# A change to a kernel

A Trainium2 kernel in raw Bass. Each change is traced through the code before it is run; then its result is given, and at the end why.

## The inputs

From the reference program:

~~~python
kernel_name = 'mk_gnn_preln_d4_gnn_r32_513a4c'
~~~

The reference program's inputs, by name, type and shape:

~~~text
x: float32 [3125, 128]
src: int32 [53125]
dst: int32 [53125]
edge_attr_128: float32 [53125, 128]
L0_gnn_Wq_w: float32 [128, 128]
L0_gnn_Wq_b: float32 [128]
L0_gnn_Wk_w: float32 [128, 128]
L0_gnn_Wk_b: float32 [128]
L0_gnn_Wv_w: float32 [128, 128]
L0_gnn_Wv_b: float32 [128]
L0_gnn_We_w: float32 [128, 128]
L0_gnn_We_b: float32 [128]
L0_gnn_a_w: float32 [1, 128]
L0_gnn_a_b: float32 [1]
L1_gnn_W: float32 [3, 128, 128]
L1_gnn_a_src: float32 [3, 128]
L1_gnn_a_dst: float32 [3, 128]
L1_gnn_b: float32 [3, 128]
L2_gnn_high_atts: float32 [1, 128]
L2_gnn_diff_atts: float32 [1, 128]
L3_gnn_W1: float32 [3, 128, 128]
L3_gnn_b1: float32 [3, 128]
L3_gnn_gamma: float32 [3, 128]
L3_gnn_beta: float32 [3, 128]
L3_gnn_bn_mean: float32 [3, 128]
L3_gnn_bn_var: float32 [3, 128]
L3_gnn_W2: float32 [3, 128, 128]
L3_gnn_b2: float32 [3, 128]
~~~

## The kernel

This version passes the check below. Parts that the changes do not touch are left out, as marked.

~~~python
import numpy as np
import concourse.bass as bass
from concourse import mybir
from contextlib import ExitStack
fp32 = mybir.dt.float32
bf16 = mybir.dt.bfloat16
fp16 = mybir.dt.float16
i32 = mybir.dt.int32
ALU = mybir.AluOpType
ACT = mybir.ActivationFunctionType
AX = mybir.AxisListType
N = 3125
E = 53125
D = 128
P = 128
NB = -(-N // P)
NP = NB * P
FULL = N // P
REST = N - FULL * P
GB = 5
NG = NB // GB
# ... lines 22 to 32 left out
SLOTS = 3
SLOPE = 0.2
EPS = 1e-5
# ... lines 36 to 39 left out
def build(nc, T, out, stop=99):
    ctx = ExitStack()
    with ctx:
        stage_sems = []
        def sem(name):
            stage_sems.append(nc.alloc_semaphore(name=name))
            return stage_sems[-1]
        def end_stage():
            nc.clear_and_free_semaphores(stage_sems)
            nc.all_engine_barrier()
            stage_sems.clear()
        def sb(scope, name, shape, dt):
            return scope.enter_context(nc.sbuf_tensor(name, shape, dt))
# ... lines 53 to 56 left out
        k_parts = nc.dram_tensor("k_parts", (NP, 3, D), bf16, kind="Internal").ap()
# ... lines 58 to 60 left out
        counts = sb(ctx, "counts", [P, NB, NP], bf16)
        ident = sb(ctx, "ident", [P, P], fp32)
        identb = sb(ctx, "identb", [P, P], bf16)
        scores = sb(ctx, "scores", [P, ET], fp32)
        class Chain:
            def __init__(self, name, engine):
                self.sem, self.engine, self.n = sem(name), engine, 0
            def __call__(self, ins):
                self.n += 1
                ins.then_inc(self.sem, 1)
                self.engine.wait_ge(self.sem, self.n)
                return ins
        def node_view(table):
            return table.rearrange("(b p) d -> p b d", p=P)
# ... lines 75 to 90 stand in the diff
                hN = sb(s, "t_h", [P, NB, D], fp32)
                st = sb(s, "t_st", [P, 4, NB], fp32)
                wraw = sb(s, "t_wraw", [P, 3, D], fp32)
                wT = sb(s, "t_wT", [P, 3, D], fp32)
                brow = sb(s, "t_brow", [P, 4, D], fp32)
# ... lines 96 to 107 stand in the diff
                    @block.sync
                    def _(sp):
                        sp.wait_ge(pad_zero, 1)
                        load_x(sp, xN, x_in)
                        for k, w in enumerate(("L0_gnn_Wq_w", "L0_gnn_Wk_w", "L0_gnn_Wv_w")):
                            sp.dma_start(wraw[:, k, :], T[w]).then_inc(w_in, 16)
                        for k, b in enumerate(("L0_gnn_Wq_b", "L0_gnn_Wk_b", "L0_gnn_Wv_b", "L0_gnn_We_b")):
                            sp.dma_start(brow[:, k, :], T[b].unsqueeze(0).broadcast_to([P, D])).then_inc(w_in, 16)
# ... lines 116 to 125 stand in the diff
                        pool.wait_ge(made, 1)
                        nc.gpsimd.affine_select(out=ident[:, :], in_=ident[:, :], compare_op=ALU.not_equal, fill=1.0,
# ... lines 128 to 138 stand in the diff
                            act.wait_ge(tr, GB * (g + 1))
                            if g:
                                act.wait_ge(mm, GB * g)
                            nc.scalar.activation(hT[:, :], pT[:, 0:CHUNK], ACT.Copy).then_inc(tr_sb, 1)
# ... lines 143 to 168 stand in the diff
                        pe.wait_ge(w_in, 16 * 7)
# ... lines 170 to 176 stand in the diff
                            for k in range(GB):
                                nc.tensor.transpose(pT[:, k * P:(k + 1) * P], hN[:, g * GB + k, :], ident[:, :]).then_inc(tr, 1)
                            pe.wait_ge(tr_sb, g + 1)
                            if g:
                                pe.wait_ge(q_sb, g)
                            for k in range(GB):
                                nc.tensor.matmul(pQ[:, k, 0:3 * D], hT[:, k * P:(k + 1) * P],
                                                 wT[:, :, :].rearrange("p t d -> p (t d)"), start=True, stop=True).then_inc(mm, 1)
        def edges():
            HB = [(0, 9), (9, 18), (18, NB)]
            QT = CT_TILES // 2
            QW = QT * P
            NT = NSUP * CT_TILES
            IN_INC = 16 * 4
            with ExitStack() as s:
# ... lines 192 to 227 left out
                S = {n: sem(f"e_{n}") for n in names}
                in_ready = [sem(f"e_in_ready{p}") for p in range(2)]
                q_ready = [sem(f"e_q_ready{p}") for p in range(4)]
                k_ready = [sem(f"e_k_ready{p}") for p in range(4)]
# ... lines 232 to 238 left out
                with nc.Block() as block:
                    @block.sync
                    def _(sp):
                        sp.wait_ge(S["pad"], 2)
                        for name, to in (("src", src_i), ("dst", dst_i)):
# ... lines 244 to 247 left out
                            sp.dma_start(to[rows:rows + 1, full, 0:left], v[m + rows * CT_TILES:E].unsqueeze(0)).then_inc(S["idx_in"], 16)
                        sp.dma_start(win_i[:, :], T["dst"][0:full * SUPER + 1:SUPER].unsqueeze(0).broadcast_to([P, NSUP]),
                                     allow_slow_non_contiguous=True).then_inc(S["idx_in"], 16)
                        sp.dma_start(weT[:, :], T["L0_gnn_We_w"]).then_inc(S["w_in"], 16)
                        sp.dma_start(a_row[:, :], T["L0_gnn_a_w"].broadcast_to([P, D])).then_inc(S["w_in"], 16)
                        sp.dma_start(a_bias[:, :], T["L0_gnn_a_b"].unsqueeze(0).broadcast_to([P, 1])).then_inc(S["w_in"], 16)
                        def load_window(i, par):
                            at = sp.value_load(win_i[0:1, bass.ds(i, 1)], min_val=0, max_val=NP - WIN)
                            sp.dma_start(k_win[0:WIN, par, :, :], k_parts[bass.ds(at, WIN), :, :]).then_inc(in_ready[par], 16)
                        def load(i, par):
# ... lines 258 to 260 left out
                            sp.dma_start(dst_row[0:WIN, par, :], T["dst"][bass.ds(i * SUPER, SUPER)].unsqueeze(0).broadcast_to([WIN, SUPER])
                                         ).then_inc(in_ready[par], 16)
                            load_window(i, par)
                        def load_tail(i, par):
# ... lines 265 to 268 left out
                            sp.dma_start(e_in[rows:rows + 1, par, 0:left, :], e_rows[m + rows * CT_TILES:E, :].unsqueeze(0)).then_inc(in_ready[par], 16)
                            sp.dma_start(dst_row[0:WIN, par, 0:TAIL], T["dst"][m:E].unsqueeze(0).broadcast_to([WIN, TAIL])).then_inc(in_ready[par], 16)
# ... lines 271 to 325 left out
                    def _(act):
# ... lines 327 to 331 left out
                        with act.Fori(0, NSUP // 2) as h:
                            for n in range(4):
# ... lines 334 to 337 left out
                                if q == 1:
# ... lines 339 to 341 left out
                                    for a, (b0, b1) in enumerate(HB):
                                        ins = nc.scalar.activation(found[:, b0 * WIN:b1 * WIN], pC[:, a * 512:a * 512 + (b1 - b0) * WIN], ACT.Copy)
# ... lines 344 to 348 left out
                    def _(dve):
# ... lines 350 to 361 left out
                        step(nc.vector.tensor_tensor(key[:, :, :], key[:, :, :], lo[:, :, :], ALU.subtract))
# ... lines 363 to 374 left out
                        nc.vector.tensor_reduce(small[:, 0:1], dstf.rearrange("p s j -> p (s j)"), AX.X, ALU.max).then_inc(S["fl_r"], 1)
                        dve.wait_ge(S["fl_t"], 1)
                        nc.vector.tensor_reduce(small[0:1, 1:2], pS[0:1, 0:P], AX.X, ALU.max).then_inc(S["fl_r"], 1)
# ... lines 378 to 497 left out
        def general_counts(flag, iota, key, lo, src_i, dst_i, z, e_in, zeros, key_oh, lo_oh, small, pC, HB):
# ... lines 499 to 504 left out
            S = {n: sem(f"c_{n}") for n in ("made", "used", "zeroed", "stored", "own")}
# ... lines 506 to 508 left out
            with nc.Block() as block:
                @block.vector
                def _(dve):
                    with dve.If(dve.value_load(flag[0:1, 0:1], min_val=0, max_val=1) > 0):
# ... lines 513 to 523 left out
                        with dve.Fori(0, NP // GWIN) as w:
# ... lines 525 to 535 left out
                            with dve.Fori(0, GROUPS) as t:
# ... lines 537 to 540 left out
                                ins.then_inc(S["made"], 1)
# ... lines 542 to 547 left out
                def _(pe):
                    with pe.If(pe.value_load(flag[0:1, 0:1], min_val=0, max_val=1) > 0):
                        pe.wait_ge(S["zeroed"], 1)
                        pe.sem_inc(S["stored"], 1)
                        with pe.Fori(0, NP // GWIN) as w:
                            pe.wait_ge(S["stored"], w + 1)
                            for a, (b0, b1) in enumerate(HB):
                                nc.tensor.matmul(pC[:, a * 512:a * 512 + (b1 - b0) * GWIN], zero[:, 0:P], zero[:, 0:(b1 - b0) * GWIN], start=True, stop=False,
                                                 skip_group_check=True)
                            with pe.Fori(0, GROUPS) as t:
                                pe.wait_ge(S["made"], w * GROUPS + t + 1)
                                for n in range(SLOTS):
                                    for a, (b0, b1) in enumerate(HB):
                                        ins = nc.tensor.matmul(pC[:, a * 512:a * 512 + (b1 - b0) * GWIN], lo_oh[:, n, :],
                                                               key_oh[:, n, b0 * GWIN:b1 * GWIN], start=False, stop=True, skip_group_check=True)
                                ins.then_inc(S["used"], 1)
        def edge_softmax(hN):
            HC = 25
            LS = 5
            with ExitStack() as s:
# ... lines 568 to 591 left out
                idx_in, const, row_t, col_t = sem("s_idx_in"), sem("s_const"), sem("s_row_t"), sem("s_col_t")
                row_ready, rc_ready, c_ready = sem("s_row_ready"), sem("s_rc"), sem("s_c")
                hi_ready, lo_ready, hist = sem("s_hi_ready"), sem("s_lo_ready"), sem("s_hist")
                own, pad, zeroed, turned = sem("s_own"), sem("s_pad"), sem("s_zeroed"), sem("s_turned")
                step = Chain("s_dve", nc.vector)
                passes = [(0, "max"), (1, "max"), (0, "sum"), (1, "sum")]
                with nc.Block() as block:
                    @block.sync
                    def _(sp):
                        sp.wait_ge(pad, 1)
                        sp.dma_start(dst_i[0:EP, 1:ET + 1], T["dst"].rearrange("(p j) -> p j", p=EP)).then_inc(idx_in, 16)
                        sp.dma_start(dst_i[1:EP, 0:1], T["dst"][ET - 1:E - ET:ET].unsqueeze(1), allow_slow_non_contiguous=True).then_inc(idx_in, 16)
                        sp.dma_start(dst_i[0:EP - 1, ET + 1:ET + 2], T["dst"][ET:E:ET].unsqueeze(1), allow_slow_non_contiguous=True).then_inc(idx_in, 16)
                    @block.gpsimd
                    def _(pool):
# ... lines 607 to 610 left out
                        def weigh(i, par):
                            v = slice(0, EP)
                            pool.wait_ge(own, i + 1)
                            for k in range(3):
                                ins = nc.gpsimd.tensor_tensor(hi_al[v, par, :, k, :], hi_oh[v, par, :, :],
                                                              alpha[v, k, bass.ds(i * HC, HC)].unsqueeze(2).broadcast_to([EP, HC, NB]), ALU.mult)
# ... lines 617 to 623 left out
                    def _(dve):
# ... lines 625 to 630 left out
                        step(nc.vector.tensor_scalar(pen[v, :], link[v, :], BIG, BIG, ALU.mult, ALU.subtract))
                        step(nc.vector.tensor_reduce(col[v, 1:2], link[v, 0:ET], AX.X, ALU.min))
                        step(nc.vector.tensor_reduce(col[v, 2:3], link[v, 1:ET + 1], AX.X, ALU.min))
                        val = scores
                        for n, (back, kind) in enumerate(passes):
# ... lines 636 to 646 left out
                            nc.vector.tensor_scalar(col[v, 3:4], col[v, 3:4], BIG if kind == "max" else 1.0,
                                                    BIG if kind == "max" else 0.0, ALU.mult, ALU.subtract).then_inc(row_ready, 1)
# ... lines 649 to 660 left out
                            if n == 1:
                                step(nc.vector.tensor_tensor(fwd[v, :], fwd[v, :], bwd[v, :], ALU.max))
                                nc.vector.tensor_tensor(scores[v, :], scores[v, :], fwd[v, :], ALU.subtract).then_inc(c_ready, 1)
                                dve.wait_ge(c_ready, 2)
                        step(nc.vector.tensor_tensor(fwd[v, :], fwd[v, :], bwd[v, :], ALU.add))
                        step(nc.vector.tensor_tensor(fwd[v, :], fwd[v, :], scores[v, :], ALU.subtract))
                        step(nc.vector.reciprocal(bwd[v, :], fwd[v, :]))
                        step(nc.vector.tensor_tensor(fwd[v, :], scores[v, :], bwd[v, :], ALU.mult))
                        for k in range(3):
                            step(nc.vector.tensor_copy(alpha[v, k, :], fwd[v, :]))
                            if k < 2:
                                step(nc.vector.tensor_tensor(fwd[v, :], fwd[v, :], alpha[v, k, :], ALU.subtract))
                        step(nc.vector.tensor_scalar(dst_i[v, :], dst_i[v, :], P - 1, None, ALU.bitwise_and))
                        step(nc.vector.tensor_copy(lo[v, :], dst_i[v, 1:ET + 1]))
                        step(nc.vector.tensor_tensor(hi[v, :], dstF[v, 1:ET + 1], lo[v, :], ALU.subtract))
                        step(nc.vector.tensor_scalar(hi[v, :], hi[v, :], 1.0 / P, None, ALU.mult))
                        dve.wait_ge(const, 2)
                        def make_hi(i, par):
                            nc.vector.tensor_tensor(hi_oh[v, par, :, :], hi[v, bass.ds(i * HC, HC)].unsqueeze(2).broadcast_to([EP, HC, NB]),
                                                    iota25[v, :].unsqueeze(1).broadcast_to([EP, HC, NB]), ALU.is_equal).then_inc(own, 1)
# ... lines 681 to 720 left out
                                ins = nc.tensor.matmul(pN[0:3 * NB, 0:P], hi_al[v, par, j, :, :].rearrange("p k b -> p (k b)"),
                                                       lo_oh[v, (par * (HC // LS) + j // LS) % 2, j % LS, :], start=False, stop=True, skip_group_check=True)
                                if j % LS == LS - 1:
                                    ins.then_inc(hist, 1)
                        with pe.Fori(0, ET // HC // 2) as i:
                            products(i * 2, 0)
                            products(i * 2 + 1, 1)
                        products(ET // HC - 1, 0)
                        pe.wait_ge(own, ET // HC + 1)
                        nc.tensor.transpose(pX[:, 0:3 * NB], parts[:, :], ident[0:3 * NB, 0:3 * NB]).then_inc(turned, 1)
        def residual(tag, hN, first=False, last=False, loops=None):
            with ExitStack() as s:
                xN = sb(s, f"{tag}_x", [P, NB, D], fp32)
# ... lines 734 to 740 stand in the diff
                with nc.Block() as block:
                    @block.sync
                    def _(sp):
                        if first:
                            sp.wait_ge(pad, 1)
                            load_x(sp, xN, x_in)
                            sp.dma_start(vN[:, :, :], node_view(v_table)).then_inc(x_in, 16)
                        else:
                            sp.dma_start(xN[:, :, :], node_view(x_dram)).then_inc(x_in, 16)
                        sp.wait_ge(x_new, 1)
                        if last:
                            sp.dma_start(out[0:FULL * P, :].rearrange("(b p) d -> p b d", p=P), xN[:, 0:FULL, :]).then_inc(x_out, 16)
                            sp.dma_start(out[FULL * P:N, :], xN[0:REST, FULL, :]).then_inc(x_out, 16)
                            sp.wait_ge(x_out, 32)
                        else:
                            sp.dma_start(node_view(x_dram), xN[:, :, :]).then_inc(x_out, 16)
                            sp.wait_ge(x_out, 16)
# ... lines 758 to 765 stand in the diff
                            v = flat[:, 0:(NB - 1) * own_block].rearrange("p (b n) -> p b n", n=own_block)[:, :, 0:P]
                            nc.vector.tensor_tensor(v, v, identb[:, :].unsqueeze(1).broadcast_to([P, NB - 1, P]), loops)
                            v = flat[:, (NB - 1) * own_block:NB * NP]
                            nc.vector.tensor_tensor(v, v, identb[:, :], loops)
                        if first:
                            nc.vector.memset(xN[:, FULL, :], 0.0).then_inc(pad, 1)
                            dve.wait_ge(x_in, 48)
                            step(nc.vector.tensor_tensor(vN[:, :, :], vN[:, :, :], alpha_sum[:, :].unsqueeze(2).broadcast_to([P, NB, D]), ALU.mult))
                            add = vN
                        else:
                            dve.wait_ge(x_in, 16)
                            add = hN
# ... lines 778 to 785 stand in the diff
            step(nc.vector.tensor_reduce(rng[:, 0:1], logit, AX.X, ALU.max))
            step(nc.vector.tensor_scalar(neg, logit, -1.0, None, ALU.mult))
            nc.vector.tensor_reduce(rng[:, 1:2], neg, AX.X, ALU.max).then_inc(S["rng_r"], 1)
            dve.wait_ge(S["rng_t"], 1)
            nc.vector.tensor_reduce(rng[0:1, 2:4], pR[0:1, 0:2 * P].rearrange("p (t n) -> p t n", t=2), AX.X, ALU.max).then_inc(S["rng_s"], 1)
            dve.wait_ge(S["rng_b"], 1)
            step(nc.vector.tensor_copy(rng[:, 4:6], pR[:, 2 * P:2 * P + 2]))
            step(nc.vector.tensor_tensor(rng[:, 6:7], rng[:, 4:5], rng[:, 5:6], ALU.add))
            step(nc.vector.tensor_scalar(flag[:, :], rng[:, 6:7], SAFE_RANGE, None, ALU.is_gt))
            step(nc.vector.tensor_scalar(rng[:, 6:7], rng[:, 6:7], TINY, 2.0, ALU.max, ALU.mult))
            step(nc.vector.reciprocal(rng[:, 7:8], rng[:, 6:7]))
        def logit_range_pe(pe, rng, ones, S, pR):
            pe.wait_ge(S["rng_r"], 1)
            for t in range(2):
# ... lines 800 to 803 left out
        def gat(layer, hN):
            tag = f"g{layer}"
            wide = D + 2
            with ExitStack() as s:
# ... lines 808 to 832 left out
                S = {n: sem(f"{tag}_{n}") for n in ("w_in", "const", "w_tr", "w_sb", "wa", "wa_sb", "tr", "tr_sb", "lin", "lin_sb",
# ... lines 834 to 839 left out
                with nc.Block() as block:
                    @block.sync
                    def _(sp):
                        sp.dma_start(w_ext[:, 0:D], T["L1_gnn_W"][layer, :, :]).then_inc(S["w_in"], 16)
                        sp.dma_start(a_col[:, 0:1], T["L1_gnn_a_src"][layer, :].unsqueeze(1)).then_inc(S["w_in"], 16)
                        sp.dma_start(a_col[:, 1:2], T["L1_gnn_a_dst"][layer, :].unsqueeze(1)).then_inc(S["w_in"], 16)
                        sp.dma_start(b_row[:, :], T["L1_gnn_b"][layer, :].unsqueeze(0).broadcast_to([P, D])).then_inc(S["w_in"], 16)
# ... lines 847 to 852 left out
                    def _(act):
                        def copy_hT(g):
                            act.wait_ge(S["tr"], g + 1)
                            if g >= 2:
                                act.wait_ge(S["lin"], g - 1)
                            nc.scalar.activation(hT[:, g % 2, :], pR[:, g % 2, 0:CHUNK], ACT.Copy).then_inc(S["tr_sb"], 1)
                        copy_hT(0)
                        copy_hT(1)
                        act.wait_ge(S["w_tr"], 1)
                        nc.scalar.activation(wT, pO[:, 0:D], ACT.Copy).then_inc(S["w_sb"], 1)
# ... lines 863 to 867 left out
                    def _(dve):
# ... lines 869 to 879 left out
                        nc.vector.tensor_copy(amax[:, :], rng[:, 4:5].broadcast_to([P, NB]))
                    @block.tensor
                    def _(pe):
                        def turn(g):
                            if g >= 2:
                                pe.wait_ge(S["tr_sb"], g - 1)
                            for k in range(GB):
                                ins = nc.tensor.transpose(pR[:, g % 2, k * P:(k + 1) * P], hN[:, g * GB + k, :], ident[:, :])
                            ins.then_inc(S["tr"], 1)
# ... lines 889 to 891 left out
                        nc.tensor.transpose(pO[:, 0:D], w_ext[:, 0:D], ident[:, :]).then_inc(S["w_tr"], 1)
                        pe.wait_ge(S["w_sb"], 1)
                        nc.tensor.matmul(pO[:, 0:2], wT, a_col[:, :], start=True, stop=True).then_inc(S["wa"], 1)
                        pe.wait_ge(S["wa_sb"], 1)
                        for g in range(NG):
                            pe.wait_ge(S["tr_sb"], g + 1)
# ... lines 898 to 910 left out
                own_shift_weights(tag, hN, val, diag, e1, e2, al, al2, amax, m, R, z, rz, b_row, ones, flag, pR, pO)
                end_stage()
                one_shift_weights(tag, hN, val, diag, e1_slots, e2, r2, al, al2, m, R, z, rz, rng, b_row, ones, flag, pR, pO)
        def own_shift_weights(tag, hN, val, diag, e1, e2, al, al2, amax, m, R, z, rz, b_row, ones, flag, pR, pO):
            S = {n: sem(f"{tag}m_{n}") for n in ("diag", "r_ready", "e_ready", "m_done", "p_ready", "p_used", "o_free", "z_own", "relu")}
            step = Chain(f"{tag}m_dve", nc.vector)
            with nc.Block() as block:
                @block.scalar
                def _(act):
                    with act.If(act.value_load(flag[0:1, 0:1], min_val=0, max_val=1) > 0):
                        def exponentials(c, par):
                            for b in range(NB):
                                if b == 0:
                                    act.wait_ge(S["r_ready"], c + 1)
                                last = b - SLOTS + NB if b >= SLOTS else max(x for x in range(NB) if x % SLOTS == b % SLOTS)
                                act.wait_ge(S["p_used"], c * NB + last + 1)
# ... lines 927 to 934 left out
                def _(dve):
                    with dve.If(dve.value_load(flag[0:1, 0:1], min_val=0, max_val=1) > 0):
                        step(nc.vector.tensor_tensor(amax[:, :], amax[:, :], al[:, 1, :], ALU.add))
                        step(nc.vector.scalar_tensor_tensor(m[:, :], amax[:, :], SLOPE, amax[:, :], ALU.mult, ALU.max))
                        step(nc.vector.tensor_tensor(R[:, 0, 0:NB], al[:, 1, :], m[:, :], ALU.subtract))
                        step(nc.vector.scalar_tensor_tensor(R[:, 1, 0:NB], al[:, 1, :], SLOPE, m[:, :], ALU.mult, ALU.subtract))
                        dve.sem_inc(S["m_done"], 2)
                        def make_diag(c):
                            for t in range(2):
                                ins = nc.vector.tensor_tensor(diag[:, t, :, :], ident[:, :].unsqueeze(1).broadcast_to([P, GB, P]),
                                                              R[:, t, bass.ds(c * GB, GB)].unsqueeze(2).broadcast_to([P, GB, P]), ALU.mult)
                            ins.then_inc(S["diag"], 1)
                        def weights(c, b):
# ... lines 948 to 951 left out
                            nc.vector.scalar_tensor_tensor(v, v, CLAMP, counts[:, b, bass.ds(c * CHUNK, CHUNK)], ALU.min, ALU.mult).then_inc(S["p_ready"], 1)
                        def normalise(c):
                            dve.wait_ge(S["p_used"], c * NB + NB)
                            for k0, k1 in ((0, 3), (3, GB)):
                                o = pO[:, bank_of(k0, D + 1):bank_of(k0, D + 1) + (k1 - k0) * (D + 1)].rearrange("p (b w) -> p b w", w=D + 1)
                                ins = nc.vector.tensor_scalar(z[:, k0:k1].unsqueeze(2), o[:, :, D:D + 1], TINY, None, ALU.max)
# ... lines 958 to 961 left out
                            for k in range(GB):
                                o = pO[:, bank_of(k, D + 1):bank_of(k, D + 1) + D]
                                ins = nc.vector.scalar_tensor_tensor(hN[:, bass.ds((c - 1) * GB + k, 1), :].squeeze(1), o, rz[:, k:k + 1], b_row[:, :],
                                                                     ALU.mult, ALU.add)
                            ins.then_inc(S["o_free"], 1)
                        def relu(c):
                            v = hN[:, bass.ds((c - 1) * GB, GB), :]
# ... lines 969 to 1023 left out
        def one_shift_weights(tag, hN, val, diag, e1, e2, r2, al, al2, m, R, z, rz, rng, b_row, ones, flag, pR, pO):
            S = {n: sem(f"{tag}f_{n}") for n in ("args", "exps", "diag", "r_ready", "e_ready", "m_done", "p_dve", "p_pool", "p_used",
# ... lines 1026 to 1030 left out
            with nc.Block() as block:
                @block.scalar
                def _(act):
                    with ones_if(act):
# ... lines 1035 to 1046 left out
                        def second(c, par, first=False):
# ... lines 1048 to 1063 left out
                def _(pool):
                    with ones_if(pool):
                        def weigh(c):
                            for n, b in enumerate(ON_POOL):
                                pool.wait_ge(S["m_done"], c * NB + b + 3)
                                v = e1[GAT_SLOTS[b]]
                                nc.gpsimd.tensor_tensor(v, v, counts[:, b, bass.ds(c * CHUNK, CHUNK)], ALU.mult).then_inc(S["p_pool"], 1)
# ... lines 1071 to 1073 left out
                def _(dve):
                    with ones_if(dve):
# ... lines 1076 to 1079 left out
                        nc.vector.scalar_tensor_tensor(R[:, 1, 0:NB], al[:, 1, :], SLOPE, m[:, :], ALU.mult, ALU.subtract).then_inc(S["args"], 1)
# ... lines 1081 to 1092 left out
                        def weigh(c, b):
                            if b in ON_DVE:
                                dve.wait_ge(S["m_done"], c * NB + b + 3)
                                v = e1[GAT_SLOTS[b]]
                                nc.vector.tensor_tensor(v, v, counts[:, b, bass.ds(c * CHUNK, CHUNK)], ALU.mult).then_inc(S["p_dve"], 1)
                        def normalise(c):
                            dve.wait_ge(S["o_free"], c)
                            nc.vector.tensor_scalar(z[:, :].unsqueeze(2), sums[:, :, D:D + 1], TINY, None, ALU.max).then_inc(S["z_own"], 1)
# ... lines 1101 to 1167 left out
        def destination_maxima(tag, acc, ap, al, amax, rng, pR, flag):
            S = {n: sem(f"{tag}x_{n}") for n in ("own", "ready", "turned", "reduced")}
# ... lines 1170 to 1198 left out
        def local_attention(hN):
            tag = "l2"
            WD = D + 1
            with ExitStack() as s:
# ... lines 1203 to 1222 left out
                S = {n: sem(f"{tag}_{n}") for n in ("w_in", "const", "tanh", "rng_r", "rng_t", "rng_s", "rng_b")}
                step = Chain(f"{tag}_dve", nc.vector)
                a3 = space[:, 0:NP].rearrange("p (b d) -> p b d", b=NB)
                with nc.Block() as block:
                    @block.sync
                    def _(sp):
                        sp.dma_start(w_row[:, 0, :], T["L2_gnn_high_atts"].broadcast_to([P, D])).then_inc(S["w_in"], 16)
                        sp.dma_start(w_row[:, 1, :], T["L2_gnn_diff_atts"].broadcast_to([P, D])).then_inc(S["w_in"], 16)
# ... lines 1231 to 1235 left out
                    def _(act):
                        nc.scalar.activation(val[:, :, 0:D], hN[:, :, :], ACT.Tanh).then_inc(S["tanh"], 1)
# ... lines 1238 to 1253 left out
        def one_shift(hN, tag, val, parts, turn, fin, al, A, rng, flag, pTurn, pO):
            WD = D + 1
            U = NG
            S = {n: sem(f"{tag}f_{n}") for n in ("A", "w", "turned", "copied", "used", "read", "own", "done")}
            step = Chain(f"{tag}f_dve", nc.vector)
            with nc.Block() as block:
                @block.scalar
                def _(act):
                    with act.If(act.value_load(flag[0:1, 0:1], min_val=0, max_val=1) < 1):
# ... lines 1263 to 1272 left out
                        for g in range(NG):
                            act.wait_ge(S["done"], (g + 1) * GB)
# ... lines 1275 to 1277 left out
                def _(dve):
                    with dve.If(dve.value_load(flag[0:1, 0:1], min_val=0, max_val=1) < 1):
                        nc.vector.tensor_scalar(al[:, :], al[:, :], rng[:, 4:5], None, ALU.subtract).then_inc(S["A"], 1)
# ... lines 1281 to 1292 left out
                        def finish(b, par):
# ... lines 1294 to 1304 left out
                            dve.sem_inc(S["done"], 1)
# ... lines 1306 to 1340 left out
        def own_shifts(hN, tag, val, acc, e2, ones, al, ap, amax, rng, flag, pA, pB, pC, pO):
# ... lines 1342 to 1344 left out
            S = {n: sem(f"{tag}o_{n}") for n in ("acc_ready", "acc_t", "acc_m", "diag_ready", "r_ready", "e_ready", "p_ready", "p_used",
                                                  "o_free", "c_ready", "c_used", "tanh")}
            step = Chain(f"{tag}o_dve", nc.vector)
            with nc.Block() as block:
                @block.scalar
                def _(act):
                    with act.If(act.value_load(flag[0:1, 0:1], min_val=0, max_val=1) > 0):
                        act.sem_inc(S["e_ready"], 1)
                        act.sem_inc(S["tanh"], 1)
                        with act.Fori(0, NG) as c:
                            for b in range(NB):
                                if b == 0:
                                    act.wait_ge(S["r_ready"], c + 1)
                                last = b - SLOTS + NB if b >= SLOTS else max(x for x in range(NB) if x % SLOTS == b % SLOTS)
                                act.wait_ge(S["p_used"], c * NB + last + 1)
                                nc.scalar.activation(e1[:, b % SLOTS, :], pA[:, 0:CHUNK], ACT.Exp, bias=al[:, b:b + 1]).then_inc(S["e_ready"], 1)
                            act.wait_ge(S["o_free"], c + 2)
                            nc.scalar.activation(hN[:, bass.ds(c * GB, GB), :], e2[:, :].rearrange("p (b d) -> p b d", b=GB), ACT.Tanh).then_inc(S["tanh"], 1)
                @block.vector
                def _(dve):
                    with dve.If(dve.value_load(flag[0:1, 0:1], min_val=0, max_val=1) > 0):
# ... lines 1366 to 1386 left out
                        with dve.Fori(0, NG) as c:
                            nc.vector.tensor_tensor(diag, ident[:, :].unsqueeze(1).broadcast_to([P, GB, P]),
                                                    amax[:, bass.ds(c * GB, GB)].unsqueeze(2).broadcast_to([P, GB, P]), ALU.mult).then_inc(S["diag_ready"], 1)
# ... lines 1390 to 1396 left out
                            for k0, k1 in ((0, 3), (3, GB)):
                                o = pO[:, bank_of(k0, D + 1):bank_of(k0, D + 1) + (k1 - k0) * (D + 1)].rearrange("p (b w) -> p b w", w=D + 1)
                                nc.vector.tensor_scalar(z[:, k0:k1].unsqueeze(2), o[:, :, D:D + 1], TINY, None, ALU.max).then_inc(S["acc_m"], 1)
# ... lines 1400 to 1445 left out
        def gin(hN):
# ... lines 1447 to 1450 left out
            with ExitStack() as s:
# ... lines 1452 to 1459 left out
                rest = z[:, :].rearrange("p (b d) -> p b d", b=GB)
# ... lines 1461 to 1464 left out
                S = {n: sem(f"i_{n}") for n in names}
# ... lines 1466 to 1472 left out
                with nc.Block() as block:
# ... lines 1474 to 1480 left out
                    def _(pe):
# ... lines 1482 to 1494 left out
                        def turn_back(n):
# ... lines 1496 to 1499 left out
                            ins.then_inc(S["tr"], 1)
# ... lines 1501 to 1528 left out
                    def _(act):
                        act.wait_ge(S["sd"], 1)
                        nc.scalar.activation(cols[:, VAR], cols[:, VAR], ACT.Sqrt).then_inc(S["sd_d"], 1)
                        act.wait_ge(S["bn"], 1)
                        for l in range(L):
                            for c in range(NG):
                                n = l * NG + c
                                act.wait_ge(S["m1"], n + 1)
                                if n:
                                    act.wait_ge(S["tr"], n)
# ... lines 1539 to 1544 left out
                    def _(dve):
                        def split(l, g, source):
# ... lines 1547 to 1551 left out
                            nc.vector.tensor_copy(o[:, :, 2, :], rest).then_inc(S["h_split"], 1)
# ... lines 1553 to 1561 left out
                        nc.vector.tensor_scalar(cols[:, VAR], cols[:, VAR], EPS, None, ALU.add).then_inc(S["sd"], 1)
# ... lines 1563 to 1569 left out
                        for l in range(L):
                            for c in range(NG):
# ... lines 1572 to 1574 left out
                                dve.wait_ge(S["tr"], n + 1)
# ... lines 1576 to 1580 left out
                                else:
                                    nc.vector.tensor_copy(hN[:, c * GB:(c + 1) * GB, :], turned).then_inc(S["tr_used"], 1)
# ... lines 1583 to 1589 left out
        hN = sb(ctx, "hN", [P, NB, D], fp32)
# ... lines 1591 to 1614 left out
~~~

## The check

Each version is built for the chip and then run in the instruction-level simulator with its race detector on. The run must end, and the outputs must be finite and agree with the reference within bounds. A version can fail by a data race, a semaphore race, a deadlock, NaN or inf, wrong values, a read of memory that it has not written, or a refusal by the build. The simulator fills memory that was never written with NaN and refuses most reads of bytes that still belong to an earlier tile.

## Change 1, to the kernel above

~~~diff
--- before.py
+++ after.py
@@ -75,16 +75,33 @@
         def load_x(sp, dst, done):
             sp.dma_start(dst[:, 0:FULL, :], T["x"][0:FULL * P, :].rearrange("(b p) d -> p b d", p=P)).then_inc(done, 16)
             sp.dma_start(dst[0:REST, FULL, :], T["x"][FULL * P:N, :]).then_inc(done, 16)
-        def layernorm_relu(step, dve, x, h, sq, st, tag, var_ready, std_ready):
+        HALVES = ((0, 13), (13, NB))
+        def layernorm_relu(step, dve, x, h, sq, st, done, last):
             step(nc.vector.tensor_reduce(st[:, 0, :], x[:, :, :], AX.X, ALU.add))
             step(nc.vector.tensor_scalar(st[:, 1, :], st[:, 0, :], 1.0 / D, None, ALU.mult))
-            step(nc.vector.tensor_tensor(h[:, :, :], x[:, :, :], st[:, 1, :].unsqueeze(2).broadcast_to([P, NB, D]), ALU.subtract))
-            step(nc.vector.tensor_tensor(sq[:, :, :], h[:, :, :], h[:, :, :], ALU.mult))
-            step(nc.vector.tensor_reduce(st[:, 2, :], sq[:, :, :], AX.X, ALU.add))
-            nc.vector.tensor_scalar(st[:, 3, :], st[:, 2, :], 1.0 / D, EPS, ALU.mult, ALU.add).then_inc(var_ready, 1)
-            dve.wait_ge(std_ready, 1)
+            for b0, b1 in HALVES:
+                nc.vector.tensor_tensor(h[:, b0:b1, :], x[:, b0:b1, :], st[:, 1, b0:b1].unsqueeze(2).broadcast_to([P, b1 - b0, D]),
+                                        ALU.subtract).then_inc(done["centred"], 1)
+            for n, (b0, b1) in enumerate(HALVES):
+                dve.wait_ge(done["squared"], n + 1)
+                step(nc.vector.tensor_reduce(st[:, 2, b0:b1], sq[:, b0:b1, :], AX.X, ALU.add))
+            nc.vector.tensor_scalar(st[:, 3, :], st[:, 2, :], 1.0 / D, EPS, ALU.mult, ALU.add).then_inc(done["var_ready"], 1)
+            dve.wait_ge(done["std_ready"], 1)
             step(nc.vector.reciprocal(st[:, 1, :], st[:, 0, :]))
-            step(nc.vector.tensor_tensor(h[:, :, :], h[:, :, :], st[:, 1, :].unsqueeze(2).broadcast_to([P, NB, D]), ALU.mult))
+            dve.wait_ge(done["centred"], 2)
+            for b0, b1 in HALVES:
+                ins = nc.vector.scalar_tensor_tensor(h[:, b0:b1, :], h[:, b0:b1, :], 0.0, st[:, 1, b0:b1].unsqueeze(2).broadcast_to([P, b1 - b0, D]),
+                                                     ALU.max, ALU.mult)
+                if last is not None:
+                    ins.then_inc(last, 1)
+        def square_and_root(act, h, sq, st, done):
+            for n, (b0, b1) in enumerate(HALVES):
+                act.wait_ge(done["centred"], n + 1)
+                nc.scalar.activation(sq[:, b0:b1, :], h[:, b0:b1, :], ACT.Square).then_inc(done["squared"], 1)
+            act.wait_ge(done["var_ready"], 1)
+            nc.scalar.activation(st[:, 0, :], st[:, 3, :], ACT.Sqrt).then_inc(done["std_ready"], 1)
+        def norm_sems(tag):
+            return {n: sem(f"{tag}_{n}") for n in ("centred", "squared", "var_ready", "std_ready")}
         def tables():
             with ExitStack() as s:
                 xN = sb(s, "t_x", [P, NB, D], fp32)
@@ -96,12 +113,14 @@
                 hT = sb(s, "t_hT", [P, CHUNK], fp32)
                 kp = sb(s, "t_kp", [P, GB, 3, D], bf16)
                 rest = sb(s, "t_rest", [P, GB, D], fp32)
-                qkv = xN[:, 0:15, :].rearrange("p (t b) d -> p t b d", t=3)
+                second = sb(s, "t_qkv", [P, 3, GB, D], fp32)
+                slots = (xN[:, 0:3 * GB, :].rearrange("p (t b) d -> p t b d", t=3), second[:, :, :, :])
                 pT = pb(s, "t_pT", [P, 1024])
                 pQ = pb(s, "t_pQ", [P, GB, 512])
                 x_in, w_in, made, id_made = sem("t_x_in"), sem("t_w_in"), sem("t_made"), sem("t_id_made")
-                pad_zero, h_ready, var_ready, std_ready = sem("t_pad"), sem("t_hready"), sem("t_var"), sem("t_std")
-                kp_sb = sem("t_kp_sb")
+                pad_zero, h_ready, norm, pool_own = sem("t_pad"), sem("t_hready"), norm_sems("t"), sem("t_pool")
+                kp_out = sem("t_kp_out")
+                ZERO_POOL = 8
                 w_tr, w_sb, tr, tr_sb, mm, q_sb, q_out = (sem(f"t_{n}") for n in ("w_tr", "w_sb", "tr", "tr_sb", "mm", "q_sb", "q_out"))
                 step = Chain("t_dve", nc.vector)
                 with nc.Block() as block:
@@ -116,10 +135,8 @@
                         for g in range(NG):
                             sp.wait_ge(q_sb, g + 1)
                             for k, table in enumerate((q_table, k_table, v_table)):
-                                sp.dma_start(node_view(table)[:, g * GB:(g + 1) * GB, :], qkv[:, k, :, :]).then_inc(q_out, 16)
-                            sp.wait_ge(kp_sb, g + 1)
-                            sp.dma_start(k_parts.rearrange("(b p) t d -> p b t d", p=P)[:, g * GB:(g + 1) * GB, :, :], kp[:, :, :, :]).then_inc(q_out, 16)
-                        sp.wait_ge(q_out, 64 * NG)
+                                sp.dma_start(node_view(table)[:, g * GB:(g + 1) * GB, :], slots[g % 2][:, k, :, :]).then_inc(q_out, 16)
+                        sp.wait_ge(q_out, 48 * NG)
                     @block.gpsimd
                     def _(pool):
                         nc.gpsimd.memset(ident[:, :], 0.0).then_inc(made, 1)
@@ -128,11 +145,24 @@
                                                 base=0, pattern=[[-1, P]], channel_multiplier=1).then_inc(id_made, 1)
                         pool.wait_ge(id_made, 1)
                         nc.gpsimd.tensor_copy(identb[:, :], ident[:, :]).then_inc(id_made, 1)
-                        nc.gpsimd.memset(counts[:, 0:NB // 2, :], 0.0).then_inc(made, 1)
+                        nc.gpsimd.memset(counts[:, 0:ZERO_POOL, :], 0.0)
+                        for g in range(NG):
+                            k_rows = slots[g % 2][:, 1, :, :]
+                            pool.wait_ge(q_sb, g + 1)
+                            if g:
+                                pool.wait_ge(kp_out, 16 * g)
+                            for n, ins in enumerate((lambda: nc.gpsimd.tensor_copy(kp[:, :, 0, :], k_rows),
+                                                     lambda: nc.gpsimd.tensor_tensor(rest[:, :, :], k_rows, kp[:, :, 0, :], ALU.subtract),
+                                                     lambda: nc.gpsimd.tensor_copy(kp[:, :, 1, :], rest[:, :, :]),
+                                                     lambda: nc.gpsimd.tensor_tensor(rest[:, :, :], rest[:, :, :], kp[:, :, 1, :], ALU.subtract),
+                                                     lambda: nc.gpsimd.tensor_copy(kp[:, :, 2, :], rest[:, :, :]))):
+                                ins().then_inc(pool_own, 1)
+                                pool.wait_ge(pool_own, g * 5 + n + 1)
+                            nc.gpsimd.dma_start(k_parts.rearrange("(b p) t d -> p b t d", p=P)[:, g * GB:(g + 1) * GB, :, :], kp[:, :, :, :]).then_inc(kp_out, 16)
+                        pool.wait_ge(kp_out, 16 * NG)
                     @block.scalar
                     def _(act):
-                        act.wait_ge(var_ready, 1)
-                        nc.scalar.activation(st[:, 0, :], st[:, 3, :], ACT.Sqrt).then_inc(std_ready, 1)
+                        square_and_root(act, hN, xN, st, norm)
                         act.wait_ge(w_tr, 3)
                         nc.scalar.activation(wT[:, :, :].rearrange("p t d -> p (t d)"), pQ[:, 0, 0:3 * D], ACT.Copy).then_inc(w_sb, 1)
                         for g in range(NG):
@@ -143,26 +173,22 @@
                     @block.vector
                     def _(dve):
                         nc.vector.memset(xN[:, FULL, :], 0.0).then_inc(pad_zero, 1)
-                        nc.vector.memset(counts[:, NB // 2:NB, :], 0.0)
+                        clear = np.linspace(ZERO_POOL, NB, NG + 2).astype(int).tolist()
+                        nc.vector.memset(counts[:, clear[0]:clear[1], :], 0.0)
                         dve.wait_ge(w_in, 16 * 7)
                         step(nc.vector.tensor_tensor(brow[:, 1, :], brow[:, 1, :], brow[:, 3, :], ALU.add))
                         dve.wait_ge(x_in, 32)
-                        layernorm_relu(step, dve, xN, hN, xN, st, "t", var_ready, std_ready)
-                        nc.vector.tensor_scalar(hN[:, :, :], hN[:, :, :], 0.0, None, ALU.max).then_inc(h_ready, 1)
+                        layernorm_relu(step, dve, xN, hN, xN, st, norm, h_ready)
                         for g in range(NG):
+                            nc.vector.memset(counts[:, clear[g + 1]:clear[g + 2], :], 0.0)
                             dve.wait_ge(mm, GB * (g + 1))
-                            if g:
-                                dve.wait_ge(q_out, 64 * g)
+                            if g >= 2:
+                                dve.wait_ge(q_out, 48 * (g - 1))
+                                dve.wait_ge(pool_own, 5 * (g - 1))
                             nc.vector.tensor_tensor(
-                                qkv[:, :, :, :].rearrange("p t b d -> p b t d"),
+                                slots[g % 2].rearrange("p t b d -> p b t d"),
                                 pQ[:, :, 0:3 * D].rearrange("p b (t d) -> p b t d", t=3),
                                 brow[:, 0:3, :].unsqueeze(1).broadcast_to([P, GB, 3, D]), ALU.add).then_inc(q_sb, 1)
-                            dve.wait_ge(q_sb, g + 1)
-                            step(nc.vector.tensor_copy(kp[:, :, 0, :], qkv[:, 1, :, :]))
-                            step(nc.vector.tensor_tensor(rest[:, :, :], qkv[:, 1, :, :], kp[:, :, 0, :], ALU.subtract))
-                            step(nc.vector.tensor_copy(kp[:, :, 1, :], rest[:, :, :]))
-                            step(nc.vector.tensor_tensor(rest[:, :, :], rest[:, :, :], kp[:, :, 1, :], ALU.subtract))
-                            nc.vector.tensor_copy(kp[:, :, 2, :], rest[:, :, :]).then_inc(kp_sb, 1)
                     @block.tensor
                     def _(pe):
                         pe.wait_ge(id_made, 1)
@@ -170,7 +196,7 @@
                         for k in range(3):
                             nc.tensor.transpose(pQ[:, 0, k * D:(k + 1) * D], wraw[:, k, :], ident[:, :]).then_inc(w_tr, 1)
                         pe.wait_ge(w_sb, 1)
-                        pe.wait_ge(h_ready, 1)
+                        pe.wait_ge(h_ready, 2)
                         for g in range(NG):
                             if g:
                                 pe.wait_ge(tr_sb, g)
@@ -734,7 +760,7 @@
                 vN = sb(s, f"{tag}_v", [P, NB, D], fp32)
                 st = sb(s, f"{tag}_st", [P, 4, NB], fp32)
                 pad, x_in, x_new, x_out = (sem(f"{tag}_{n}") for n in ("pad", "x_in", "x_new", "x_out"))
-                var_ready, std_ready = sem(f"{tag}_var"), sem(f"{tag}_std")
+                norm = norm_sems(tag)
                 step = Chain(f"{tag}_dve", nc.vector)
                 flat = counts[:, :, :].rearrange("p b n -> p (b n)")
                 own_block = NP + P
@@ -758,8 +784,7 @@
                     @block.scalar
                     def _(act):
                         if not last:
-                            act.wait_ge(var_ready, 1)
-                            nc.scalar.activation(st[:, 0, :], st[:, 3, :], ACT.Sqrt).then_inc(std_ready, 1)
+                            square_and_root(act, hN, vN, st, norm)
                     @block.vector
                     def _(dve):
                         if loops is not None:
@@ -778,8 +803,7 @@
                         nc.vector.tensor_tensor(xN[:, :, :], xN[:, :, :], add[:, :, :], ALU.add).then_inc(x_new, 1)
                         dve.wait_ge(x_new, 1)
                         if not last:
-                            layernorm_relu(step, dve, xN, hN, vN, st, tag, var_ready, std_ready)
-                            nc.vector.tensor_scalar(hN[:, :, :], hN[:, :, :], 0.0, None, ALU.max)
+                            layernorm_relu(step, dve, xN, hN, vN, st, norm, None)
         def bank_of(k, w):
             return k * w if k < 3 else 512 + (k - 3) * w
         def logit_range(step, dve, logit, rng, neg, S, pR, flag):
~~~

### Trace

**Step 1. The hunks in order.**
- `layernorm_relu` is cut in halves (0,13) and (13,25). ScalarE squares through `square_and_root`, and the relu merges into `scalar_tensor_tensor`. Touches x, h, sq, st rows 0 to 3, and semaphores centred, squared, var_ready, std_ready.
- `tables` buffers: `second` [P,3,5,D] fp32 is added, `slots` alternates xN[0:15] with it, and `kp_out`, `pool_own`, `ZERO_POOL` appear.
- SP: three table stores per trip from `slots[g % 2]`, 48 on `q_out` per trip, final wait 48*NG.
- Pool: memset of counts 0:8, then the bf16 split of k, then its own store on `kp_out`.
- ScalarE of `tables` calls `square_and_root`.
- VectorE: counts memsets in pieces, new waits in the g loop, split removed.
- PE: `h_ready` 2.
- `residual`: `norm` semaphores, same helper, `last` None.

**Step 2. Layernorm order in `tables`, where sq is xN.** Can ScalarE overwrite x before it is centred? Half 0's subtraction reads xN[0:13] and increments centred to 1. ScalarE then writes xN[0:13] while VectorE may read xN[13:25], which is disjoint. Half 1's square waits for centred 2. VectorE reduces each half after squared 1 and squared 2. Both centred increments come from one in-order engine, so 1 means half 0. Likewise for squared. `st[:, 1, :]` is rewritten by the reciprocal, and its readers finished before squared 2. `st[:, 0, :]` is rewritten by Sqrt after the `step` chain and var_ready. The in-place final write to h comes after squared 2, so ScalarE's reads are done. The explicit `dve.wait_ge(done["centred"], 2)` covers VectorE's own writes.

**Step 3. The merged arithmetic.** max(h,0)*r equals max(h*r,0) when r is positive, and r is 1/sqrt(var+EPS), so the values agree. The broadcast input is fp32 in SBUF, starts at partition 0 as h does, and the output shape matches. Square is a ScalarE function with a tight error budget. Pad rows are zeroed before `load_x`, so variance there is 0 and EPS keeps r finite.

**Step 4. `residual`.** sq is vN. On the first call vN is the addend, read before `x_new`, which VectorE waits on before centring, so squares come later. On the other calls the addend is hN, read before `x_new`, and centring, unless `last` holds, overwrites it afterwards. SP reads only xN. The last op carries no increment, as the removed max did, and hN is next used after the block. When `last` holds, the four semaphores stay unused, which is harmless.

**Step 5. Space.** Persistent: counts 25*3200*2 = 160000, ident 512, identb 256, scores 4*ET with ET = 53125/125 = 425 giving 1700, together 162468. `tables`: x and h 25600, st 400, wraw 1536, wT 1536, brow 2048, hT 2560 (taking CHUNK as 640), kp 3840, rest 2560, second 7680, together 47760. Total 210228, against about 208 KiB. That leaves about 2,600 bytes, enough for small rounding. The persistent hN is declared after the functions; with it allocated during `tables` the old version would already be at 215348. EP = 125 and the placing of the `tables` call are not printed. On the printed sum it fits.

**Step 6. counts coverage.** linspace(8,25,7) as integers gives 8,10,13,16,19,22,25. VectorE first clears 8:10, then g=0 10:13, g=1 13:16, g=2 16:19, g=3 19:22, g=4 22:25. Pool clears 0:8. No gap and no overlap. The dropped second `made` increment has one printed waiter, at value 1, which the ident memset supplies.

**Step 7. Pool's split.** At g=0 Pool waits q_sb 1, reads slot 0's k rows and writes kp and rest, each op followed by a `pool_own` wait: 1 to 5. The store adds 16 to `kp_out`. At g=1 it waits kp_out 16 before rewriting kp, and only one such store is ever in flight, so the count is exact. At g=4 it waits 64, and the end wait is 80. Operands are SBUF only, legal for GpSimd, and the store has no cast. The lambdas are called inside their own iteration, so `k_rows` is right.

**Step 8. Deadlock.** VectorE g=2 needs pool_own 5 and q_out 48, both fed from q_sb 1. PE g needs tr_sb and q_sb g, and h_ready reaches 2 from the two halves. VectorE g=4 needs pool_own 15 and q_out 144, fed by trips 0 to 2. No cycle.

**Step 9. Slot reuse against SP's stores.** VectorE has `if g >= 2: dve.wait_ge(q_out, 48 * (g - 1))`. SP issues three stores from `slots[g % 2]`, each `.then_inc(q_out, 16)`, after `sp.wait_ge(q_sb, g + 1)` alone. Trip by trip:
- g=0: VectorE writes slot 0, q_sb 1. SP issues stores A0, A1, A2.
- g=1: no q_out wait. VectorE writes slot 1, q_sb 2. SP issues B0, B1, B2 without waiting for the A stores.
- g=2: VectorE waits q_out 48 and then overwrites slot 0.

Does 48 mean that A0, A1, A2 are complete? Six stores, worth 96, may be in flight on the one semaphore. A0, A1 and B0 also make 48, as do partial engine increments. The Trainium skill's DMA page says completion is not FIFO per issuing engine, and describes exactly this two-in-flight sharing letting a wait pass early. So the wait can be met by different increments while A2 still reads slot 0.

**Step 10. Does another wait close it?** `dve.wait_ge(pool_own, 5 * (g - 1))` says only that Pool read the k rows; Pool never waits on q_out. PE and ScalarE waits involve no q_out. SP's only q_out wait is after the loop. At g=3, 96 can be reached with trip 2's stores in flight, and at g=4 144 with trip 3's, likewise open. The old code waited 64*g with exactly 64*g outstanding, so no other increment could meet it. The printed edge stage keeps `in_ready` per parity, but these stores have one `q_out`. The suspicion stands.

**Step 11. PSUM.** pQ is rewritten by PE after q_sb g, and VectorE reads after mm 5*(g+1). Pool no longer touches anything derived directly from pQ. Order holds.

**Step 12. Weighing.** Layernorm halves, Pool's split, memset coverage and space close. The one fault is the `q_out` wait in trips 2 to 4, met ambiguously by stores of two trips. It is at root a wait that different increments can satisfy, with a possible overwrite of a slot under a reading DMA as its consequence. The forecast is that the race detector reports a semaphore race there, with the data race as the second label; a pass would need same-queue DMAs to be treated as ordered.

Verdict before the run: it fails with a semaphore race (chance of passing: 27 in 100).

### Result

The version failed with a semaphore race.

~~~text
SemaphoreRace: DVE (I-218) waits for semaphore $118 t_q_out >= 48, which can be met by SP (I-63) (incremented it to 16), SP (I-64) (incremented it to 32), SP (I-65) (incremented it to 48) and also by SP (I-67) (incremented it to 64), SP (I-68) (incremented it to 80), SP (I-69) (incremented it to 96): on hardware the wait may pass after either.
~~~

## Why change 1 failed

Another version passed the same check. Against the failing version:

~~~diff
--- before.py
+++ after.py
@@ -121,7 +121,8 @@
                 pad_zero, h_ready, norm, pool_own = sem("t_pad"), sem("t_hready"), norm_sems("t"), sem("t_pool")
                 kp_out = sem("t_kp_out")
                 ZERO_POOL = 8
-                w_tr, w_sb, tr, tr_sb, mm, q_sb, q_out = (sem(f"t_{n}") for n in ("w_tr", "w_sb", "tr", "tr_sb", "mm", "q_sb", "q_out"))
+                w_tr, w_sb, tr, tr_sb, mm, q_sb = (sem(f"t_{n}") for n in ("w_tr", "w_sb", "tr", "tr_sb", "mm", "q_sb"))
+                q_out = [sem(f"t_q_out{k}") for k in range(2)]
                 step = Chain("t_dve", nc.vector)
                 with nc.Block() as block:
                     @block.sync
@@ -135,8 +136,9 @@
                         for g in range(NG):
                             sp.wait_ge(q_sb, g + 1)
                             for k, table in enumerate((q_table, k_table, v_table)):
-                                sp.dma_start(node_view(table)[:, g * GB:(g + 1) * GB, :], slots[g % 2][:, k, :, :]).then_inc(q_out, 16)
-                        sp.wait_ge(q_out, 48 * NG)
+                                sp.dma_start(node_view(table)[:, g * GB:(g + 1) * GB, :], slots[g % 2][:, k, :, :]).then_inc(q_out[g % 2], 16)
+                        for k in range(2):
+                            sp.wait_ge(q_out[k], 48 * ((NG + 1 - k) // 2))
                     @block.gpsimd
                     def _(pool):
                         nc.gpsimd.memset(ident[:, :], 0.0).then_inc(made, 1)
@@ -183,7 +185,7 @@
                             nc.vector.memset(counts[:, clear[g + 1]:clear[g + 2], :], 0.0)
                             dve.wait_ge(mm, GB * (g + 1))
                             if g >= 2:
-                                dve.wait_ge(q_out, 48 * (g - 1))
+                                dve.wait_ge(q_out[g % 2], 48 * (g // 2))
                                 dve.wait_ge(pool_own, 5 * (g - 1))
                             nc.vector.tensor_tensor(
                                 slots[g % 2].rearrange("p t b d -> p b t d"),
~~~

SP sends three 16-count stores per trip from `slots[g % 2]`, all on one semaphore: `.then_inc(q_out, 16)`. Before trip 1's stores it waits only `sp.wait_ge(q_sb, g + 1)`, with g = 1. VectorE supplies q_sb 2 without any `q_out` wait, because the wait stands under `if g >= 2`. Six stores can thus be in flight, worth 96. At g = 2, `dve.wait_ge(q_out, 48 * (g - 1))` asks for 48. I-63, I-64 and I-65 can give that (16, 32, 48), and so can increments from I-67, I-68 and I-69 (64, 80, 96 in issue order). VectorE may then overwrite slot 0 while a trip 0 store still reads it.

The repair makes `q_out` a list of two, increments `q_out[g % 2]`, and waits `48 * (g // 2)`: 48, 48 and 96 at g = 2, 3, 4. Each value is everything issued so far on that parity, so no other increment can meet it. The final waits are 144 and 96. This is a cure.

The deciding rule comes from the Trainium skill's DMA page: completion is not FIFO per issuing engine, and two DMAs in flight on one semaphore can pass a wait early. The message agrees. A chip can be harmed: table rows of trip 0 could take trip 2's data (not run).

The trace in hindsight. The forecast was right. Step 9 decided it, with the count of 96 in flight against a wait for 48; step 10 ruled out other closing waits. Step 11 is false where it says "Pool no longer touches anything derived directly from pQ": Pool now reads `k_rows` from the slots that VectorE fills from pQ, and before the change it did not. The layernorm halves, the Pool split and the memset pieces stand in the version that passed, which settles them for the check. Step 5 rested on left-out lines for EP and the `tables` call; the passing version shows that the space suffices.

To carry over. When a change to double buffering lets the DMAs of two trips be in flight at once, compare each wait value with everything already issued on that semaphore. If more can be outstanding than the wait asks for, and the surplus is ordered neither after the wait nor after the increments that it counts, the wait does not show which slot's stores are done.
